# A change to a kernel

A Trainium2 kernel in raw Bass. Each change is traced through the code before it is run; then its result is given, and at the end why.

## The inputs

From the reference program:

~~~python
kernel_name = 'mk_early_fusion_d1_tok_img4096_r4_9c5c8c'
~~~

The reference program's inputs, by name, type and shape:

~~~text
x: float32 [16, 128, 64, 2]
txt: float32 [16, 77, 1024]
L0_tok_log_dt: float32 [128]
L0_tok_B: float32 [128, 64, 2]
L0_tok_inv_A_real: float32 [128, 64]
L0_tok_A_imag: float32 [128, 64]
L0_attn_Wqkv: float32 [1024, 1088]
L0_attn_Wo: float32 [1024, 1024]
L0_ffn_base_W: float32 [1024, 1024]
L0_ffn_base_b: float32 [1024]
L0_ffn_router_W: float32 [15, 1024]
L0_ffn_router_b: float32 [15]
L0_ffn_A: float32 [8, 16, 1024]
L0_ffn_B: float32 [8, 1024, 16]
L0_ffn_expert_map: int32 [15]
~~~

## The kernel

This version passes the check below. Parts that the changes do not touch are left out, as marked.

~~~python
import math
from contextlib import ExitStack
import numpy as np
import concourse.bass as bass
from concourse import mybir
F32, F32R, I32 = mybir.dt.float32, mybir.dt.float32r, mybir.dt.int32
ALU, ACT, AX = mybir.AluOpType, mybir.ActivationFunctionType, mybir.AxisListType
SEQS, CH, STATES = 16, 128, 64
TXT, DM = 77, 1024
S = CH + TXT
TOK = SEQS * S
HEADS, HD = 32, 32
KC = DM // 128
EXPERTS, RANK, ROUTES = 8, 16, 15
ER = EXPERTS * RANK
EPS = 1e-5
AH = DM // 128
ROUND = 1.5 * 2.0 ** 23
TWO_PI = 6.28318
HCH = 16
MIX_STEPS = CH // HCH
# ... lines 22 to 24 left out
SLOTS = 9
BANKS = 3
GH = 8
# ... lines 28 to 36 left out
NEWTON = 3
# ... lines 38 to 41 left out
def wait_apart(eng, sem, count, met, met_count=1):
# ... lines 43 to 48 left out
class Chain:
    def __init__(self, eng, sem, base=0, met=None):
        self.eng, self.sem, self.base, self.n, self.met = eng, sem, base, 0, met
    def issued(self, ins):
        self.n += 1
        ins.then_inc(self.sem, 1)
    def wait(self, apart=False):
        if apart:
            wait_apart(self.eng, self.sem, self.base + self.n, self.met)
        else:
            self.eng.wait_ge(self.sem, self.base + self.n)
    def done(self, ins, apart=False):
        self.n += 1
        ins.then_inc(self.sem, 1)
        if apart:
            wait_apart(self.eng, self.sem, self.base + self.n, self.met)
        else:
            self.eng.wait_ge(self.sem, self.base + self.n)
RSQRT_LINKS = 1 + 3 * NEWTON
def rsqrt_step(nc, k, y, v, t):
    if k == 0:
        return nc.vector.tensor_scalar(y.bitcast(I32), v.bitcast(I32), -0.5, RSQRT_GUESS, ALU.mult, ALU.add)
    if k % 3 == 1:
        return nc.vector.tensor_tensor(t, y, y, ALU.mult)
    if k % 3 == 2:
        return nc.vector.scalar_tensor_tensor(out=t, in0=t, scalar=-0.5, in1=v, op0=ALU.mult, op1=ALU.mult)
    return nc.vector.scalar_tensor_tensor(out=y, in0=t, scalar=1.5, in1=y, op0=ALU.add, op1=ALU.mult)
# ... lines 76 to 82 left out
    link(v.scalar_tensor_tensor(out=r, in0=n, scalar=-0.693359375, in1=x, op0=ALU.mult, op1=ALU.add))
    link(v.scalar_tensor_tensor(out=r, in0=n, scalar=0.693359375 - math.log(2.0), in1=r, op0=ALU.mult, op1=ALU.add))
    link(v.tensor_scalar(y, r, 1.0 / 5040, None, ALU.mult))
    for k in (6, 5, 4, 3, 2, 1):
        link(v.scalar_tensor_tensor(out=y, in0=y, scalar=1.0 / math.factorial(k), in1=r, op0=ALU.add, op1=ALU.mult))
    link(v.tensor_scalar(n.bitcast(I32), n, 2.0 ** 23, 127 * 2.0 ** 23, ALU.mult, ALU.add))
    link(v.scalar_tensor_tensor(out=y, in0=y, scalar=1.0, in1=n, op0=ALU.add, op1=ALU.mult))
def mixer_block(nc, ctx, io, W):
    def sb(name, shape, dt=F32):
        return ctx.enter_context(nc.sbuf_tensor(name, shape, dt))
    def sem(name):
        return ctx.enter_context(nc.semaphore(name))
    xre, xim = sb("xre", [128, CH, SEQS]), sb("xim", [128, CH, SEQS])
    par = sb("par", [128, 5, CH])
    bvals, avals, phase = sb("bvals", [128, 128]), sb("avals", [128, AH]), sb("phase", [128, 6])
    small = sb("small", [128, 6, CH])
    tab = sb("tab", [128, 4, CH, AH])
    turn_b, mag_b = (W["ht"][:, 2 * i:2 * i + 2, :].rearrange("p s d -> p (s d)").rearrange("p (h b) -> p h b", h=HCH) for i in range(2))
# ... lines 101 to 112 stand in the diff
    ph_ready, sin_ready, tab_ready = sem("ph_ready"), sem("sin_ready"), sem("tab_ready")
    frac_ready, wave_ready = sem("frac_ready"), sem("wave_ready")
    q_ready, x2_ready, x_ready = sem("q_ready"), sem("x2_ready"), sem("x_ready")
    mix_done, y_copied = sem("mix_done"), sem("y_copied")
    y_stored, w2_copied = sem("y_stored"), sem("w2_copied")
    LDT_IAR, BRE, BIM, AIM = par[:, 0:2], par[:, 2], par[:, 3], par[:, 4]
    DT, ARE, RE, TURNS, DRE, DIM_ = (small[:, i] for i in range(6))
    early = X2[:, 1].rearrange("p h a c -> p (h a c)")[:, 0:10 * CH].rearrange("p (i h) -> p i h", h=CH)
    TH, F_D, SIN1, SIN2, T0, T1, T2, T3, INV, T4 = (early[:, i] for i in range(10))
    DT_ARE, PAIR0, PAIR1 = small[:, 0:2], early[:, 4:6], early[:, 6:8]
    G1, G2 = tab[:, 0], tab[:, 3]
    PIECES = KC + 1
    h_rows = io["h_dram"].rearrange("(c s) (a b) -> a c s b", s=S, b=128)
    def piece(dst, k):
        return dst[:, k * DM:(k + 1) * DM]
# ... lines 128 to 133 stand in the diff
            halves = (slice(0, 64), slice(64, 128))
            sp.dma_start(par[:], io["par"]).then_inc(par_loaded, 16)
            for dst, name in ((bvals, "bvals"), (avals, "avals"), (phase, "phase")):
                sp.dma_start(dst[:], io[name]).then_inc(steps_loaded, 16)
            for dst, name in ((xre, "x_re"), (xim, "x_im")):
# ... lines 139 to 170 stand in the diff
                sp.dma_start(W["ht"][0:CH, 2 * c, :], io["h_dram"][c * S:c * S + CH, :]).then_inc(W["h_loaded"][2 * c], 16)
            sp.wait_ge(txt_copied, 16)
            sp.wait_ge(w2_copied, 32)
            sp.wait_ge(ident_loaded, 16)
        @block.scalar
        def _(act):
# ... lines 177 to 182 left out
            for i in (1, 2):
                act.wait_ge(ph_ready, 1 + i)
                nc.scalar.activation(tab[:, i], tab[:, i], ACT.Sin, scale=-TWO_PI, bias=phase[:, 2 * i + 1:2 * i + 2]).then_inc(sin_ready, 1)
# ... lines 186 to 189 left out
            def magnitudes(step):
                if step == 0:
# ... lines 192 to 206 stand in the diff
                elif step >= 2:
                    act.wait_ge(y_stored, STORED_STEP * (step - 1))
                for q in range(BANKS_STEP):
                    act.wait_ge(mix_done, step * BANKS_STEP + q + 1)
# ... lines 211 to 229 stand in the diff
            one = Chain(dve, chain)
            link, free = one.done, one.issued
            v = nc.vector
# ... lines 233 to 240 left out
            v.scalar_tensor_tensor(out=F_D, in0=F_D, scalar=ROUND, in1=TURNS, op0=ALU.subtract, op1=ALU.subtract).then_inc(ph_ready, 1)
            dve.wait_ge(steps_loaded, 16 * STEPS_LOADS)
            tb, ab = TURNS.unsqueeze(2).to_broadcast((128, CH, AH)), avals[:].unsqueeze(1).to_broadcast((128, CH, AH))
            link(v.tensor_tensor(tab[:, 0], tb, ab, ALU.mult))
            for i in (1, 2):
                link(v.tensor_scalar(tab[:, i], tab[:, 0], phase[:, 2 * i:2 * i + 1], ROUND, ALU.add, ALU.add))
                v.scalar_tensor_tensor(out=tab[:, i], in0=tab[:, i], scalar=ROUND, in1=tab[:, 0], op0=ALU.subtract, op1=ALU.subtract).then_inc(ph_ready, 1)
            dve.wait_ge(re_ready, 1)
# ... lines 249 to 255 stand in the diff
                    dve.wait_ge(frac_ready, step)
                link(v.tensor_tensor(turn_b[:], TURNS[:, hs].unsqueeze(2).to_broadcast((128, HCH, 128)),
                                     bvals[:].unsqueeze(1).to_broadcast((128, HCH, 128)), ALU.mult))
# ... lines 259 to 262 left out
                v.scalar_tensor_tensor(out=q, in0=q, scalar=ROUND, in1=turn_b[:], op0=ALU.subtract, op1=ALU.subtract).then_inc(frac_ready, 1)
# ... lines 264 to 293 left out
            def tables(part, link, free):
# ... lines 295 to 305 left out
                v.scalar_tensor_tensor(out=G2[:, hs], in0=td, scalar=-1.0, in1=te, op0=ALU.mult, op1=ALU.subtract).then_inc(tab_ready, 1)
            dve.wait_ge(sin_ready, 5)
            tables(0, link, free)
            for step in range(MIX_STEPS):
# ... lines 310 to 314 left out
                dve.wait_ge(tab_ready, 1 if step < MIX_STEPS // 2 else 2)
                if step == 0:
                    one.wait()
                    dve.wait_ge(x_loaded, 16 * X_LOADS)
                v.tensor_tensor(X[:, step % 2], xre[:, hs].unsqueeze(2).to_broadcast((128, HCH, AH, SEQS)),
# ... lines 320 to 349 stand in the diff
                    if j % 4 == 3:
                        last.then_inc(mix_done, 1)
def attention_block(nc, ctx, io, W):
    def sb(name, shape, dt=F32):
        return ctx.enter_context(nc.sbuf_tensor(name, shape, dt))
    def pb(name, shape):
        return ctx.enter_context(nc.psum_tensor(name, shape, F32))
    def sem(name):
        return ctx.enter_context(nc.semaphore(name))
# ... lines 359 to 361 left out
    ht = W["ht"]
# ... lines 363 to 373 left out
    P = sb("P", [128, 2, GH, CH + S])
# ... lines 375 to 382 left out
    const_loaded, const_ready = sem("att_const_loaded"), sem("att_const_ready")
    h_loaded = W["h_loaded"]
    chain = sem("att_dve_chain")
    xn_ready = sem("xn_ready")
# ... lines 387 to 398 left out
    ta_hi, ta_lo, half_done, half_read, res_stored = sem("ta_hi"), sem("ta_lo"), sem("half_done"), sem("half_read"), sem("res_stored")
# ... lines 400 to 402 left out
    MAIN = [("q", 0), ("q", 1), ("q", 2), "kv", ("q", 3), ("q", 4), ("q", 5), ("q", 6), ("q", 7)]
    Q_SLOT = [MAIN.index(("q", k)) for k in range(KC)]
    KV_SLOT = MAIN.index("kv")
    MAIN_BANK = [0, 1, 0, 1, 0, 1, 0, 1, 2]
    VT_BANK = 2
    V_SLOT = 6
    LN_SLOT = SLOTS - 1
    LN_AT, LN_BANK, FIRST_BANK = [0, 1, 3, 4, 6, 8, 10, 12], [0, 1, 0, 1, 1, 1, 1, 1], [i % BANKS for i in range(KC)]
    def ln_chunk(slot, i, after):
        at = (slot - LN_SLOT) % SLOTS * GH + i - after
        return LN_AT.index(at) if at in LN_AT else None
# ... lines 414 to 422 left out
    def att_unit(slot, lag):
        for back in range(2):
            if slot + back * SLOTS - lag in SCORE_SLOT:
                return back, SCORE_SLOT.index(slot + back * SLOTS - lag)
# ... lines 427 to 439 stand in the diff
        at = GH * slot + i - OUT_FROM - after
        return (at // KC, at % KC) if 0 <= at < HALVES * KC else (None, None)
    def part_of(w, n):
        if MAIN[n] == "kv":
            return w[:, KC * DM:(KC + 1) * DM].rearrange("p (k m) -> p k m", k=KC)
# ... lines 445 to 448 left out
    def half_of(x, half):
        return x[:, half * KC // 2:(half + 1) * KC // 2, :]
# ... lines 451 to 457 left out
        for slot in range(SLOTS):
# ... lines 459 to 467 left out
    with nc.Block() as block:
        @block.sync
        def _(sp):
            def load_h(p, s):
                c, t0, n = TILES[s]
                r0 = p * PT + (c * S + t0)
                sp.dma_start(ht[0:n, s, :], io["h_dram"][bass.ds(r0, n), :]).then_inc(h_loaded[s], 16)
            def stack_q(p, k):
                g, r = k // 2, k % 2
                wait_apart(sp, main_read, SLOTS * p + Q_SLOT[k] + 1, const_loaded, 32)
                wait_count(sp, scores_done, 64 * p + 16 * g - 16)
                for row, src in ((0, q_hi), (HD, q_hi), (2 * HD, q_lo)):
                    sp.dma_start(Qs[row:row + HD, g % 2, 4 * r:4 * r + 4, :].bitcast(F32),
                                 src[:, r, :].bitcast(F32)).then_inc(q_stacked[r], 16)
# ... lines 482 to 486 left out
            def load_wo(n):
                if n >= WO_RING:
                    sp.wait_ge(wo_lo, 2 * (n - WO_RING + 1))
                if MAIN[n] == "kv":
                    src = io["BT"].rearrange("p (k m) -> p k m", k=KC)
                else:
                    j = MAIN[n][1]
                    src = io["Wo"][j]
                sp.dma_start(wo_stage(n), src).then_inc(wo_loaded[n], 16)
            def load_at(t, par, done):
                sp.dma_start(W["at"][:, par], io["att_dram"].rearrange("(k p) t -> p k t", p=128)[:, :, t * 128:(t + 1) * 128]).then_inc(done, 16)
            def load_res(t):
                sp.dma_start(ht[:, RES_SLOT[t], :], io["h_dram"][t * 128:(t + 1) * 128, :]).then_inc(res_loaded[t], 16)
            def store_res(t):
                sp.wait_ge(half_read, 2 * t + 2)
                sp.dma_start(io["h_dram"][t * 128:(t + 1) * 128, :], ht[:, RES_SLOT[t], :]).then_inc(res_stored, 16)
            def body(p, first, last):
                for slot, main, sj, tj, aj in slots(p, first, last):
# ... lines 505 to 517 left out
                        for t in range(2):
                            load_at(t, t, ta_loaded[t])
                    if last is True and slot == 8:
# ... lines 521 to 538 stand in the diff
                    if slot == 0 and not first:
                        stack_q(p - 1, 7)
# ... lines 541 to 552 left out
        def _(pe):
            def scores(p, j, i):
                g, b = j // 2, j % 2
                if i == 0:
                    for q in q_stacked:
                        pe.wait_ge(q, 16 * STACKS * (4 * p + g + 1))
                    if j == 0:
                        pe.wait_ge(main_read, SLOTS * p + KV_SLOT + 1)
# ... lines 561 to 568 left out
            def turn(p, j, i):
# ... lines 570 to 572 left out
                bank, src = pt[i % 2], P[:, j % 2, i, :]
                nc.tensor.transpose(bank[:, 0:CH], src[:, 0:CH], ident[:])
                nc.tensor.transpose(bank[:, CH:S], src[0:TXT, CH:2 * CH], ident[0:TXT, 0:TXT])
                nc.tensor.transpose(bank[0:TXT, S:S + TXT], src[0:TXT, 2 * CH:CH + S],
                                    ident[0:TXT, 0:TXT]).then_inc(transposed, 1)
# ... lines 578 to 596 left out
            def turn_ln(p, i):
                banks = banks_of(p)
                if i == 0:
                    pe.wait_ge(xn_ready, 4 * p + 4)
                if banks[i] in banks[:i]:
                    pe.wait_ge(ln_read, KC * p + max(k for k in range(i) if banks[k] == banks[i]) + 1)
                else:
                    wait_count(pe, main_read, SLOTS * p - 2 + banks[i])
                for s, (c, t0, n) in enumerate(TILES):
                    at = c * S + t0
                    last = nc.tensor.transpose(pr[banks[i]][:, at:at + n], ht[0:n, s, i * 128:(i + 1) * 128], ident[0:n, 0:n])
                last.then_inc(ln_turned, 1)
            def turn_v(p):
                wait_apart(pe, main_read, SLOTS * p, const_ready)
# ... lines 611 to 615 left out
            def main_step(p, slot, what, i):
                if i == 0:
# ... lines 618 to 625 left out
                    else:
                        pe.wait_ge(main_read, SLOTS * p + slot - 1)
# ... lines 628 to 630 left out
                if what == "kv":
                    last = three(out, wkv, slice(0, 128), i)
                else:
                    last = three(out, wq, slice(128 * what[1], 128 * what[1] + 128), i)
                if i == KC - 1:
                    last.then_inc(main_done, 1)
            def out_step(half, k):
# ... lines 638 to 644 stand in the diff
                        pe.wait_ge(main_read, SLOTS * PAIRS - 2 + half)
                    else:
                        pe.wait_ge(half_read, half - BANKS + 1)
                cols = slice(512 * (half % 2), 512 * (half % 2) + 512)
                for m, (a, b) in enumerate(((0, 0), (0, 1), (1, 0))):
                    last = nc.tensor.matmul(pr[half % BANKS][:, 0:512], aT[t % 2][a][:, k, :], wq[b][:, k, cols],
# ... lines 651 to 670 left out
            pe.wait_ge(const_ready, 1)
# ... lines 672 to 675 left out
        def _(act):
            def exp_head(p, j, i):
                act.wait_ge(scores_biased, 64 * p + 8 * j + i + 1)
                for t, (rows, cols) in enumerate(((slice(0, CH), slice(0, CH)), (slice(0, TXT), slice(CH, CH + S)))):
                    at = (rows, j % 2, i // 4, t, slice(i % 4, i % 4 + 1))
# ... lines 681 to 683 left out
            def a_hi(t):
# ... lines 685 to 687 left out
                nc.scalar.activation(aT[t % 2][0], W["at"][:, t % 2], ACT.Copy).then_inc(ta_hi, 1)
            def hi_ln(p, i):
                act.wait_ge(ln_turned, KC * p + i + 1)
                nc.scalar.activation(xT[0][:, i, :], pr[banks_of(p)[i]][:, 0:PT], ACT.Copy).then_inc(ln_hi, 1)
            def hi_part(p, slot):
                what, src = MAIN[slot], pr[MAIN_BANK[slot]]
                act.wait_ge(main_done, SLOTS * p + slot + 1)
                if what == "kv":
# ... lines 696 to 700 left out
                    nc.scalar.activation(vT[96:128, :], src[96:128, 0:PT], ACT.Copy).then_inc(main_hi, 1)
                else:
                    k = what[1]
                    wait_count(act, q_stacked[k % 2], 16 * STACKS * (4 * p + k // 2))
                    nc.scalar.activation(q_hi[:, k % 2, :], src[:, 0:PT], ACT.Copy, scale=-SCALE).then_inc(main_hi, 1)
            def body(p, first, last):
                for slot, main, sj, tj, aj in slots(p, first, last):
                    for i in range(GH):
# ... lines 709 to 718 left out
                        if k is not None:
                            act.wait_ge(wo_loaded[k // 2], 16)
                            nc.scalar.activation(half_of(part_of(W["wq_hi"], k // 2), k % 2), half_of(wo_stage(k // 2), k % 2),
                                                 ACT.Copy).then_inc(wo_hi, 1)
                        if last is None and GH * slot + i in A_HI_AT:
                            a_hi(A_HI_AT.index(GH * slot + i))
                        if i == 6 and aj is not None:
# ... lines 726 to 728 left out
                            nc.scalar.activation(att[:, j % 2].rearrange("p c t -> p (c t)"), av[:, 0:2 * S], ACT.Copy).then_inc(att_copied, 1)
            act.wait_ge(const_ready, 1)
# ... lines 731 to 734 left out
        def _(pool):
            def body(p, first, last):
                for slot, main, sj, tj, aj in slots(p, first, last):
                    for unit, half in ((tj, 1), (sj, 0)):
# ... lines 739 to 741 left out
                        pool.wait_ge(recip_done, 16 * q + 2 * j + half + 1)
                        for t, (n, cols) in enumerate(((CH, slice(0, CH)), (TXT, slice(CH, CH + S)))):
                            w = P[0:n, j % 2, 4 * half:4 * half + 4, cols]
                            r = rden[0:n, j % 2, half, t, :].unsqueeze(2).to_broadcast((n, 4, cols.stop - cols.start))
                            lastp = nc.gpsimd.tensor_tensor(w, w, r, ALU.mult)
                        lastp.then_inc(probs_ready, 1)
# ... lines 748 to 753 stand in the diff
            visit(body)()
        RECIP_AT = (5, 2)
        LO_AT, KV_LO_AT = 1, 3
        STATS_AT, RSTD_RATE = 14, 1
        APPLY_AT, APPLY_EVERY = 38, 1
        CHAINS = 8 + 4 + 1 + RSQRT_LINKS
        @block.vector
        def _(dve):
            v = nc.vector
            def bias_head(p, j, i):
                wait_apart(dve, scores_done, 64 * p + 8 * j + i + 1, const_loaded, 32)
                for t, (n, cols, m) in enumerate(((CH, slice(0, CH), slice(CH, 2 * CH)), (TXT, slice(CH, CH + S), slice(0, S)))):
                    lastv = v.tensor_tensor_reduce(P[0:n, j % 2, i, cols], sc[i % 2][0:n, cols], mask[0:n, m], 1.0, 3.0e38,
                                                   ALU.add, ALU.min, nmax[0:n, j % 2, i // 4, t, i % 4:i % 4 + 1])
                lastv.then_inc(scores_biased, 1)
            def recip(p, j, half):
                dve.wait_ge(exp_done, 64 * p + 8 * j + 4 * half + 4)
                v.reciprocal(rden[:, j % 2, half], den[:, j % 2, half]).then_inc(recip_done, 1)
            def copy_turned(p, j, i):
                dve.wait_ge(transposed, 64 * p + 8 * j + i + 1)
# ... lines 774 to 782 stand in the diff
                dve.wait_ge(res_loaded[t], 16)
                v.tensor_tensor(ht[:, RES_SLOT[t], cols], pr[half % BANKS][:, 0:512], ht[:, RES_SLOT[t], cols], ALU.add).then_inc(half_read, 1)
            def lo_ln(p, i):
                dve.wait_ge(ln_hi, KC * p + i + 1)
                v.tensor_tensor(xT[1][:, i, :], pr[banks_of(p)[i]][:, 0:PT], xT[0][:, i, :].bitcast(F32), ALU.subtract).then_inc(ln_read, 1)
            def lo_part(p, slot):
                what, src = MAIN[slot], pr[MAIN_BANK[slot]]
                dve.wait_ge(main_hi, SLOTS * p + slot + 1)
                if what == "kv":
                    rows = src[HD:2 * HD, 0:PT].rearrange("p (b t) -> p b t", b=2)
                    for var in range(2):
                        at = Ks[HD:2 * HD, var, :, 0:S]
                        lastv = v.tensor_tensor(at, rows, at.bitcast(F32), ALU.subtract)
                    lastv.then_inc(main_read, 1)
                else:
                    k = what[1]
                    v.scalar_tensor_tensor(out=q_lo[:, k % 2, :], in0=src[:, 0:PT], scalar=-SCALE,
                                           in1=q_hi[:, k % 2, :].bitcast(F32), op0=ALU.mult, op1=ALU.subtract).then_inc(main_read, 1)
            def copy_v(p):
                dve.wait_ge(vt_turned, p + 1)
                wait_count(dve, av_done, 8 * p)
                src = pr[VT_BANK][:, 0:128].rearrange("p (b t d) -> p b t d", b=2, t=2)
                v.tensor_copy(V0[:], src[:, :, 0, :])
                v.tensor_copy(V1[0:TXT], src[0:TXT, :, 1, :]).then_inc(vt_read, 1)
            def ln_stats(p, step, link):
                s, part = step // 3, step % 3
                n = TILES[s][2]
                if part == 0:
                    dve.wait_ge(h_loaded[s], 16 * (p + 1))
                if part < 2:
                    link.issued(v.bn_stats(stats[0:n, s, part, :], ht[0:n, s, 512 * part:512 * part + 512]))
                else:
                    link.wait(apart=link.met is not None)
                    link.issued(v.bn_aggr(mv[0:n, s, :], stats[0:n, s].rearrange("p a b -> p (a b)")))
            def ln_rstd(step, link):
                link.wait()
                if step == 0:
# ... lines 820 to 831 stand in the diff
                    for i in range(GH):
                        chunk, pair = ln_chunk(slot, i, 2), ln_pair(p, slot, first, last)
                        if chunk is not None and pair is not None:
                            lo_ln(pair, chunk)
# ... lines 836 to 843 left out
                        k = wo_piece(last, slot, i, LO_AFTER)
                        if k is not None:
# ... lines 846 to 853 stand in the diff
                            recip(*tj, 1)
                        if i == RECIP_AT[0] and sj is not None:
                            recip(*sj, 0)
                        if last is False:
                            turn = GH * slot + i
# ... lines 859 to 867 left out
                        if turning is not None:
                            copy_turned(*turning, (i + 4) % GH)
            v.memset(den[:], 1.0)
            v.memset(mv[:], 1.0)
# ... lines 872 to 884 stand in the diff
                lo_ln(0, i)
            visit(body)()
def mlp_block(nc, ctx, io, W):
    def sb(name, shape, dt=F32):
        return ctx.enter_context(nc.sbuf_tensor(name, shape, dt))
    def pb(name):
        return ctx.enter_context(nc.psum_tensor(name, [128, 512], F32))
    def sem(name):
        return ctx.enter_context(nc.semaphore(name))
    ident = W["ident"]
    PIECES = KC + 2
    COLS = ARW + DM
    TURN_AT = 5
    CHUNKS = [(0, 390), (390, 780), (780, COLS)]
    w_hi, w_lo = sb("w2_hi", [128, KC, COLS], F32R), sb("w2_lo", [128, KC, COLS], F32R)
    def w2_part(w, k):
        if k < KC:
            return w[:, k, ARW:COLS]
        half = (k - KC) * KC // 2
# ... lines 904 to 907 left out
    def part(hi_lo, off, n, w):
# ... lines 909 to 912 left out
    base_b, rout_b = W["ht"][:, 3, :], sb("rout_b", [128, ROUTES])
    emap, emapf, sel_map = sb("emap", [128, ROUTES], I32), sb("emapf", [128, ROUTES]), sb("sel_map", [128, EXPERTS, ROUTES])
    at, a_loaded = W["at"], W["a_loaded"]
    aT = [sb("aT_hi", [128, 2, KC, 128], F32R), sb("aT_lo", [128, 2, KC, 128], F32R)]
# ... lines 917 to 926 left out
    OUT_AT = [(max(lo, ARW) - lo, slice(max(lo, ARW) - ARW, hi - ARW)) for lo, hi in CHUNKS]
    const_loaded, w_loaded = sem("mlp_const_loaded"), [sem(f"w2_loaded{i}") for i in range(PIECES)]
    hi_split, lo_split = sem("w2_hi_done"), sem("w2_lo_done")
    r_loaded = [sem("r_loaded0"), sem("r_loaded1")]
    a_hi, a_lo, wo_done, wo_read = sem("a_hi"), sem("a_lo"), sem("wo_done"), sem("wo_read")
# ... lines 932 to 935 left out
    base_done, first_read, out_ready, setup, chain = sem("base_done"), sem("b0_read"), sem("out_ready"), sem("mlp_setup"), sem("mlp_chain")
# ... lines 937 to 955 left out
    with nc.Block() as block:
        @block.sync
        def _(sp):
            def load_att(t, par, n):
                wait_count(sp, a_lo, t - 1)
                sp.dma_start(at[:, par, :, 0:n], io["att_dram"].rearrange("(k p) t -> p k t", p=128)[:, :, bass.ds(row0(t), n)]).then_inc(a_loaded[par], 16)
# ... lines 962 to 966 left out
            for k in range(PIECES):
                sp.dma_start(raw(k), srcs[k]).then_inc(w_loaded[k], 16)
# ... lines 969 to 972 left out
            def body(t, par, half_t, n, n1, n2):
                if n2 and attends(t + 2):
                    load_att(t + 2, par, n2)
                if n2 and not attends(t + 2):
                    if t + 2 == FULL:
                        sp.wait_ge(out_stored[par], 16 * half_t)
                    else:
                        sp.wait_ge(a_lo, t + 1)
# ... lines 981 to 1048 left out
        def _(act):
            def x_hi(t, n):
                for half in range(2):
                    act.wait_ge(xT_done, 2 * t + half + 1)
                    src = x_ps[half][:, :].rearrange("p (q t) -> p q t", q=4)[:, :, 0:n]
# ... lines 1054 to 1087 left out
        def _(dve):
# ... lines 1089 to 1107 left out
            def x_lo(t, n, half):
                dve.wait_ge(xT_hi, 2 * t + half + 1)
                src = x_ps[half][:, :].rearrange("p (q t) -> p q t", q=4)[:, :, 0:n]
                c = slice(4 * half, 4 * half + 4)
                v.tensor_tensor(xT[1][:, c, 0:n], src, xT[0][:, c, 0:n].bitcast(F32), ALU.subtract).then_inc(xT_lo, 1)
            def add_base(t, par, n, i):
                at_col, cols = OUT_AT[i]
# ... lines 1115 to 1134 left out
            def body(t, par, half_t, n, n1, n2):
# ... lines 1136 to 1142 left out
                v.tensor_tensor(zT[1][:, 0:n], z_ps[:, 0:n], zT[0][:, 0:n].bitcast(F32), ALU.subtract).then_inc(zT_lo, 1)
# ... lines 1144 to 1158 left out
            for k in range(PIECES):
                dve.wait_ge(hi_split, k + 1)
                v.tensor_tensor(w2_part(w_lo, k), raw(k), w2_part(w_hi, k).bitcast(F32), ALU.subtract).then_inc(lo_split, 1)
# ... lines 1162 to 1171 left out
def build(nc, io):
    with ExitStack() as whole:
        W = {"ident": whole.enter_context(nc.sbuf_tensor("ident", [128, 128], F32))}
        W["ht"] = whole.enter_context(nc.sbuf_tensor("ht", [128, 4, DM], F32))
        W["h_loaded"] = [whole.enter_context(nc.semaphore(f"h_loaded{i}")) for i in range(4)]
        for n in ("wq_hi", "wq_lo"):
            W[n] = whole.enter_context(nc.sbuf_tensor(n, [128, (KC + 1) * DM], F32R))
        with ExitStack() as ctx:
            mixer_block(nc, ctx, io, W)
        W["at"] = whole.enter_context(nc.sbuf_tensor("at", [128, 2, KC, 128], F32))
        W["a_loaded"] = [whole.enter_context(nc.semaphore(f"a_loaded{i}")) for i in range(2)]
# ... lines 1183 to 1193 left out
    for slot in range(2):
# ... lines 1195 to 1217 left out
def kernel(**inputs):
# ... lines 1219 to 1221 left out
    x, wqkv = g["x"], g["L0_attn_Wqkv"]
    arw = np.zeros((DM, 144), np.float32)
    arw[:, 0:ER] = g["L0_ffn_A"].reshape(ER, DM).T
    arw[:, ER:ER + ROUTES] = g["L0_ffn_router_W"].T
    laid = {
        "x_re": x[..., 0].transpose(2, 1, 0),
        "x_im": x[..., 1].transpose(2, 1, 0),
# ... lines 1229 to 1235 stand in the diff
        "router_b": g["L0_ffn_router_b"],
        "ARW": arw.reshape(KC, 128, 144).transpose(1, 0, 2),
        "BT": g["L0_ffn_B"].transpose(0, 2, 1).reshape(ER, DM),
# ... lines 1239 to 1242 left out
    arrays, io = {}, {}
    for name, a in laid.items():
        a = np.ascontiguousarray(a)
        arrays[f"in_{name}"] = a
# ... lines 1247 to 1252 stand in the diff
    build(nc, io)
    r = run_bass_kernel_spmd(nc, [arrays], core_ids=[0])
    return r.results[0]["out_0"].reshape(SEQS, S, DM)
~~~

## The check

Each version is built for the chip and then run in the instruction-level simulator with its race detector on. The run must end, and the outputs must be finite and agree with the reference within bounds. A version can fail by a data race, a semaphore race, a deadlock, NaN or inf, wrong values, a read of memory that it has not written, or a refusal by the build. The simulator fills memory that was never written with NaN and refuses most reads of bytes that still belong to an earlier tile.

## Change 1, to the kernel above

~~~diff
--- before.py
+++ after.py
@@ -101,12 +101,11 @@
     Q = sb("Q", [128, QRING, HCH, 128])
     X, X2 = sb("X", [128, 2, HCH, AH, SEQS]), sb("X2", [128, 2, HCH, AH, SEQS])
     Y = sb("Y", [128, 2, HCH, 128])
-    stage = sb("w_stage", [128, 2, DM])
     BANKS_STEP = HCH // 4
     ps = [ctx.enter_context(nc.psum_tensor(f"mix_ps{i}", [128, 4, 128], F32)) for i in range(2 * BANKS_STEP)]
     par_loaded, steps_loaded, x_loaded = sem("par_loaded"), sem("steps_loaded"), sem("x_loaded")
     ident_loaded, txt_copied = sem("ident_loaded"), sem("txt_copied")
-    w_loaded = [sem("w_loaded0"), sem("w_loaded1")]
+    w_loaded, wqkv_copied = [sem(f"w_loaded{i}") for i in range(3)], sem("wqkv_copied")
     w_hi, w_lo = sem("w_hi"), sem("w_lo")
     chain, mag_ready = sem("mix_dve_chain"), sem("mag_ready")
     re_ready, tanh_ready, base_turns = sem("re_ready"), sem("tanh_ready"), sem("base_turns")
@@ -128,6 +127,14 @@
     STORED_STEP = 16 * AH
     STEPS_LOADS, X_LOADS = 3, 4
     LAST, QUARTERS = MIX_STEPS - 1, 4
+    FINE = LAST - 1
+    Q_PARTS = FINE + 2 * QUARTERS
+    SP_LAST = 2
+    scratch = tab[:, 1].rearrange("p h a -> p (h a)")
+    st = scratch[:, 0:24].rearrange("p (c a b) -> p c a b", c=2, a=2)
+    mvt = scratch[:, 24:28].rearrange("p (c a) -> p c a", c=2)
+    rs, rt, ve = (scratch[:, 28 + 2 * i:30 + 2 * i] for i in range(3))
+    txt_done = sem("txt_done")
     with nc.Block() as block:
         @block.sync
         def _(sp):
@@ -139,32 +146,23 @@
                 for half in halves:
                     sp.dma_start(dst[half], io[name]).then_inc(x_loaded, 16)
             sp.dma_start(W["ident"][:], io["ident"]).then_inc(ident_loaded, 16)
-            def load_piece(k):
-                if k >= 2:
-                    sp.wait_ge(w_lo, k - 1)
-                if k < KC:
-                    sp.dma_start(stage[:, k % 2, :], io["Wqkv"][k * 128:(k + 1) * 128, 0:DM]).then_inc(w_loaded[k % 2], 64)
-                else:
-                    kv = stage[:, k % 2, :].rearrange("p (k m) -> p k m", m=128)
-                    src = io["Wqkv"][:, DM:DM + 2 * HD].rearrange("(k p) m -> p k m", p=128)
-                    for q in range(4):
-                        sp.dma_start(kv[:, :, q * HD:(q + 1) * HD],
-                                     src[:, :, (q // 3) * HD:(q // 3 + 1) * HD]).then_inc(w_loaded[k % 2], 16)
-            load_piece(0)
-            load_piece(1)
+            sp.dma_start(io["wqkv_dram"], io["Wqkv"]).then_inc(wqkv_copied, 16)
             sp.dma_start(io["h_dram"].rearrange("(c s) d -> c s d", s=S)[:, CH:S, :], io["txt"]).then_inc(txt_copied, 16)
             for step in range(MIX_STEPS):
-                if step + 2 < PIECES:
-                    load_piece(step + 2)
+                if step == 0:
+                    sp.wait_ge(wqkv_copied, 16)
+                    for n in range(PIECES // 3):
+                        cols = slice(3 * n * DM, (3 * n + 3) * DM)
+                        sp.dma_start(W["wq_lo"][:, cols].bitcast(F32), io["wqkv_dram"][:, cols]).then_inc(w_loaded[n], 16)
                 if step == 1:
                     for dst, name in (("base_dram", "base_WT"), ("arw_dram", "ARW")):
                         sp.dma_start(io[dst], io[name]).then_inc(w2_copied, 16)
-                if step == MIX_STEPS - 1:
-                    sp.wait_ge(q_ready, LAST + QUARTERS)
+                if step == FINE:
+                    sp.wait_ge(q_ready, Q_PARTS)
                     for c in range(2):
                         sp.dma_start(W["ht"][0:TXT, 2 * c + 1, :], io["txt"][c]).then_inc(W["h_loaded"][2 * c + 1], 16)
                 sp.wait_ge(y_copied, step + 1)
-                for a in range(AH if step < LAST else AH // 2):
+                for a in range(AH if step < LAST else SP_LAST):
                     sp.dma_start(h_rows[a][:, step * HCH:(step + 1) * HCH, :], Y[a * SEQS:(a + 1) * SEQS, step % 2]).then_inc(y_stored, 16)
             sp.wait_ge(y_stored, STORED_STEP * MIX_STEPS)
             for c in range(2):
@@ -192,15 +190,15 @@
                     act.wait_ge(ph_ready, 4)
                     nc.scalar.activation(tab[:, 3], tab[:, 3], ACT.Exp).then_inc(sin_ready, 1)
                 else:
-                    act.wait_ge(q_ready, step)
+                    act.wait_ge(q_ready, step if step < LAST else FINE + QUARTERS)
                 for j in range(HCH):
                     h = step * HCH + j
                     last = nc.scalar.activation(mag_b[:, j, :], bvals[:], ACT.Exp, scale=RE[:, h:h + 1])
                     if j == HCH - 1 or (step == LAST and j % 4 == 3):
                         last.then_inc(mag_ready, 1)
             def hi_piece(k):
-                act.wait_ge(w_loaded[k % 2], 64 * (k // 2 + 1))
-                nc.scalar.activation(piece(W["wq_hi"], k), stage[:, k % 2, :], ACT.Copy).then_inc(w_hi, 1)
+                act.wait_ge(w_loaded[k // 3], 16)
+                nc.scalar.activation(piece(W["wq_hi"], k), piece(W["wq_lo"], k).bitcast(F32), ACT.Copy).then_inc(w_hi, 1)
             def copy_out(step):
                 if step == 1:
                     act.wait_ge(tab_ready, 2)
@@ -211,19 +209,17 @@
                     last = nc.scalar.activation(Y[:, step % 2, 4 * q:4 * q + 4, :], ps[step % 2 * BANKS_STEP + q][:], ACT.Copy)
                 last.then_inc(y_copied, 1)
             for step in range(MIX_STEPS):
-                if step == LAST:
-                    hi_piece(PIECES - 1)
                 for part in ((wave, magnitudes) if step % 2 == 0 or step == LAST else (magnitudes, wave)):
                     part(step)
-                if step == 0:
-                    hi_piece(0)
-                if step < LAST:
-                    hi_piece(step + 1)
+                if 2 <= step < LAST:
+                    hi_piece(step - 2)
                 if step >= 1:
                     copy_out(step - 1)
+            for k in range(LAST - 2, PIECES):
+                hi_piece(k)
             copy_out(LAST)
             act.wait_ge(y_copied, MIX_STEPS)
-            for a in range(AH // 2, AH):
+            for a in range(SP_LAST, AH):
                 act.dma_start(h_rows[a][:, LAST * HCH:CH, :], Y[a * SEQS:(a + 1) * SEQS, LAST % 2]).then_inc(y_stored, 16)
         @block.vector
         def _(dve):
@@ -249,7 +245,7 @@
             v.tensor_tensor(tab[:, 3], RE.unsqueeze(2).to_broadcast((128, CH, AH)), ab, ALU.mult).then_inc(ph_ready, 1)
             def lo_piece(k):
                 dve.wait_ge(w_hi, k + 1)
-                v.tensor_tensor(piece(W["wq_lo"], k), stage[:, k % 2, :], piece(W["wq_hi"], k).bitcast(F32), ALU.subtract).then_inc(w_lo, 1)
+                v.tensor_tensor(piece(W["wq_lo"], k), piece(W["wq_lo"], k).bitcast(F32), piece(W["wq_hi"], k).bitcast(F32), ALU.subtract).then_inc(w_lo, 1)
             def fraction(step, link):
                 hs = slice(step * HCH, (step + 1) * HCH)
                 if step >= 1:
@@ -320,30 +316,42 @@
                                 G1[:, hs].unsqueeze(3).to_broadcast((128, HCH, AH, SEQS)), ALU.mult).then_inc(x_ready, 1)
                 v.tensor_tensor(X2[:, step % 2], xim[:, hs].unsqueeze(2).to_broadcast((128, HCH, AH, SEQS)),
                                 G2[:, hs].unsqueeze(3).to_broadcast((128, HCH, AH, SEQS)), ALU.mult).then_inc(x2_ready, 1)
-                lo_piece(step)
-                if step == LAST:
-                    lo_piece(PIECES - 1)
                 dve.wait_ge(wave_ready, step + 1)
-                for r in range(QUARTERS if step == LAST else 1):
-                    part = slice(4 * r, 4 * r + 4) if step == LAST else slice(0, HCH)
-                    dve.wait_ge(mag_ready, step + r + 1)
+                for r in range(QUARTERS if step >= FINE else 1):
+                    part = slice(4 * r, 4 * r + 4) if step >= FINE else slice(0, HCH)
+                    dve.wait_ge(mag_ready, (step + r if step == LAST else step) + 1)
                     v.tensor_tensor(Q[:, step % QRING, part], Q[:, step % QRING, part], mag_b[:, part], ALU.mult).then_inc(q_ready, 1)
                 if step == 0:
                     tables(1, link, free)
                     one.wait()
+            for k in range(PIECES):
+                lo_piece(k)
+            for c in range(2):
+                dve.wait_ge(W["h_loaded"][2 * c + 1], 16)
+                x = W["ht"][0:TXT, 2 * c + 1, :]
+                free(v.bn_stats(st[0:TXT, c, 0, :], x[:, 0:512]))
+                link(v.bn_stats(st[0:TXT, c, 1, :], x[:, 512:1024]))
+                link(v.bn_aggr(mvt[0:TXT, c, :], st[0:TXT, c].rearrange("p a b -> p (a b)")))
+            link(v.tensor_scalar(ve[0:TXT], mvt[0:TXT, :, 1], EPS, None, ALU.add))
+            for k in range(RSQRT_LINKS):
+                link(rsqrt_step(nc, k, rs[0:TXT], ve[0:TXT], rt[0:TXT]))
+            for c in range(2):
+                x = W["ht"][0:TXT, 2 * c + 1, :]
+                v.tensor_scalar(x, x, mvt[0:TXT, c, 0:1], rs[0:TXT, c:c + 1], ALU.subtract, ALU.mult).then_inc(txt_done, 1)
+            dve.wait_ge(txt_done, 2)
         @block.tensor
         def _(pe):
             for step in range(MIX_STEPS):
                 pe.wait_ge(x_ready, step + 1)
                 pe.wait_ge(x2_ready, step + 1)
-                if step < LAST:
+                if step < FINE:
                     pe.wait_ge(q_ready, step + 1)
                 if step >= 2:
                     pe.wait_ge(y_copied, step - 1)
                 for j in range(HCH):
                     out = ps[step % 2 * BANKS_STEP + j // 4][:, j % 4, :]
-                    if step == LAST and j % 4 == 0:
-                        pe.wait_ge(q_ready, step + j // 4 + 1)
+                    if step >= FINE and j % 4 == 0:
+                        pe.wait_ge(q_ready, FINE + (step - FINE) * QUARTERS + j // 4 + 1)
                     for x, first in ((X, True), (X2, False)):
                         last = nc.tensor.matmul(out, x[:, step % 2, j].rearrange("p a c -> p (a c)"),
                                                 Q[:, step % QRING, j, :], start=first, stop=not first)
@@ -427,13 +435,13 @@
         return None
     WO_PIECES = len(MAIN)
     WO_RING = 4
-    SPLIT_AT = [GH * (n + 2) + 2 + 3 * h for n in range(7) for h in range(2)] + [GH * SLOTS + 2 * n for n in range(4)]
+    SPLIT_AT = [GH * (n + 1) + 4 + 3 * h for n in range(WO_PIECES - 1) for h in range(2)] + [GH * SLOTS + 1, GH * SLOTS + 3]
     LO_AFTER = 2
     def wo_piece(last, slot, i, after=0):
         turn = GH * slot + i - after + (GH * SLOTS if last is None else 0)
         return SPLIT_AT.index(turn) if last in (True, None) and turn in SPLIT_AT else None
     OUT_FROM, HALVES = 4, 2 * EARLY
-    A_HI_AT, A_LO_AT = [0, 12, 28], [1, 14, 30]
+    A_HI_AT, A_LO_AT = [0, 12, 28], [2, 14, 30]
     RES_SLOT = [1, 2, 3]
     aT = [[w[:, :, r * 128:(r + 1) * 128] for w in xT] for r in range(2)]
     def out_half(slot, i, after=0):
@@ -521,18 +529,18 @@
                         sp.wait_ge(wo_lo, 12)
                         load_res(0)
                     if last is None and slot == 1:
-                        sp.wait_ge(ta_lo, 1)
+                        sp.wait_ge(ta_lo, 2)
                         load_at(2, 0, ta_loaded[2])
                         sp.wait_ge(wo_lo, 16)
                         for t in (1, 2):
                             load_res(t)
                     if last is None and slot == 3:
                         store_res(0)
-                        sp.wait_ge(ta_lo, 2)
+                        sp.wait_ge(ta_lo, 4)
                         load_at(EARLY + 1, 1, W["a_loaded"][1])
                     if last is None and slot == 5:
                         store_res(1)
-                        sp.wait_ge(ta_lo, 3)
+                        sp.wait_ge(ta_lo, 6)
                         load_at(EARLY, 0, W["a_loaded"][0])
                     if main is not None and slot >= 1 and isinstance(MAIN[slot - 1], tuple):
                         stack_q(p, MAIN[slot - 1][1])
@@ -638,7 +646,7 @@
                 t = half // 2
                 if k == 0:
                     if half % 2 == 0:
-                        pe.wait_ge(ta_lo, t + 1)
+                        pe.wait_ge(ta_lo, 2 * t + 2)
                     if half < 2:
                         pe.wait_ge(wo_lo, (10, 2 * WO_PIECES)[half])
                     if half < BANKS:
@@ -748,6 +756,7 @@
             nc.gpsimd.memset(Ks[:].bitcast(F32), 0.0).then_inc(rows_ready, 1)
             pool.wait_ge(rows_ready, 1)
             pool.wait_ge(const_loaded, 32)
+            pool.wait_ge(xn_ready, 4)
             nc.gpsimd.tensor_copy(Ks[96:100], crow[96:100, 16:16 + 4 * (S + 1)].rearrange("p (v b t) -> p v b t", v=2, b=2)).then_inc(rows_ready, 1)
             nc.gpsimd.tensor_copy(Qs[96:100].rearrange("p s h t -> p (s h) t"),
                                   crow[96:100, 0:16].unsqueeze(2).to_broadcast((4, 16, PT))).then_inc(rows_ready, 1)
@@ -774,9 +783,10 @@
                 if i == 0:
                     wait_count(dve, av_done, 8 * p + j - 1)
                 v.tensor_copy(PTR[:, j % 2, i, :], pt[i % 2][:, 0:S + TXT]).then_inc(pT_copied, 1)
-            def a_lo(t):
+            def a_lo(t, half):
                 dve.wait_ge(ta_hi, t + 1)
-                v.tensor_tensor(aT[t % 2][1], W["at"][:, t % 2], aT[t % 2][0].bitcast(F32), ALU.subtract).then_inc(ta_lo, 1)
+                v.tensor_tensor(half_of(aT[t % 2][1], half), half_of(W["at"][:, t % 2], half), half_of(aT[t % 2][0], half).bitcast(F32),
+                                ALU.subtract).then_inc(ta_lo, 1)
             def add_half(half):
                 t, cols = half // 2, slice(512 * (half % 2), 512 * (half % 2) + 512)
                 dve.wait_ge(half_done, half + 1)
@@ -820,12 +830,12 @@
                     link.issued(v.tensor_scalar(veps[:], mv[:, :, 1], EPS, None, ALU.add))
                 else:
                     link.issued(rsqrt_step(nc, step - 1, rstd[:], veps[:], rtmp[:]))
-            def ln_apply(p, s, link):
+            def ln_apply(p, s, link, tiles=1):
                 n = TILES[s][2]
                 if s == 0:
                     link.wait()
                 v.tensor_scalar(ht[0:n, s, :], ht[0:n, s, :], mv[0:n, s, 0:1], rstd[0:n, s:s + 1],
-                                ALU.subtract, ALU.mult).then_inc(xn_ready, 1)
+                                ALU.subtract, ALU.mult).then_inc(xn_ready, tiles)
             def body(p, first, last):
                 link = Chain(dve, chain, CHAINS * (p + 1) if last is False else 0, const_ready)
                 for slot, main, sj, tj, aj in slots(p, first, last):
@@ -846,8 +856,9 @@
                             dve.wait_ge(wo_hi, k + 1)
                             hi, lo = (half_of(part_of(W[w], k // 2), k % 2) for w in ("wq_hi", "wq_lo"))
                             v.tensor_tensor(lo, half_of(wo_stage(k // 2), k % 2), hi.bitcast(F32), ALU.subtract).then_inc(wo_lo, 1)
-                        if last is None and GH * slot + i in A_LO_AT:
-                            a_lo(A_LO_AT.index(GH * slot + i))
+                        for half in range(2):
+                            if last is None and GH * slot + i - half in A_LO_AT:
+                                a_lo(A_LO_AT.index(GH * slot + i - half), half)
                         if last is None and out_half(slot, i, 1)[1] == KC - 1:
                             add_half(out_half(slot, i, 1)[0])
                         if i == RECIP_AT[1] and tj is not None:
@@ -872,13 +883,13 @@
             for bank in pt:
                 v.memset(bank[:, 0:S + TXT], 0.0)
             link = Chain(dve, chain)
-            for s in (1, 3, 0, 2):
+            for s in (0, 2):
                 for part in range(3):
                     ln_stats(0, 3 * s + part, link)
             for step in range(RSQRT_LINKS + 1):
                 ln_rstd(step, link)
-            for s in range(4):
-                ln_apply(0, s, link)
+            for s in (0, 2):
+                ln_apply(0, s, link, 2)
             dve.wait_ge(const_loaded, 32)
             v.memset(PTR[:, 0, 0, 0:1], 0.0).then_inc(const_ready, 1)
             for i in range(KC):
@@ -1229,7 +1240,9 @@
         "txt": g["txt"],
         "par": np.concatenate([np.stack([np.broadcast_to(g["L0_tok_log_dt"], (64, CH)), g["L0_tok_inv_A_real"].T,
                                          g["L0_tok_B"][..., 0].T, g["L0_tok_B"][..., 1].T, g["L0_tok_A_imag"].T], 1)] * 2, 0),
-        "Wqkv": np.concatenate([wqkv[:, 0:DM].reshape(DM, KC, 4, HD).transpose(0, 1, 3, 2).reshape(DM, DM), wqkv[:, DM:]], 1),
+        "Wqkv": np.concatenate([wqkv[:, 0:DM].reshape(KC, 128, KC, 4, HD).transpose(1, 0, 2, 4, 3).reshape(128, KC * DM),
+                                wqkv[:, [*[DM + i % HD for i in range(3 * HD)], *range(DM + HD, DM + 2 * HD)]]
+                                .reshape(KC, 128, 128).transpose(1, 0, 2).reshape(128, DM)], 1),
         "Wo": g["L0_attn_Wo"].reshape(KC, 128, KC, 128).transpose(2, 1, 0, 3),
         "base_WT": g["L0_ffn_base_W"].T,
         "base_b": g["L0_ffn_base_b"],
@@ -1247,6 +1260,7 @@
         io[name] = nc.dram_tensor(f"in_{name}", a.shape, mybir.dt.from_np(a.dtype), kind="ExternalInput").ap()
     io["h_dram"] = nc.dram_tensor("h_dram", (TOK, DM), F32, kind="Internal").ap()
     io["att_dram"] = nc.dram_tensor("att_dram", (DM, TOK), F32, kind="Internal").ap()
+    io["wqkv_dram"] = nc.dram_tensor("wqkv_dram", (128, (KC + 1) * DM), F32, kind="Internal").ap()
     io["base_dram"] = nc.dram_tensor("base_dram", (DM, DM), F32, kind="Internal").ap()
     io["arw_dram"] = nc.dram_tensor("arw_dram", (128, KC, ARW), F32, kind="Internal").ap()
     io["out"] = nc.dram_tensor("out_0", (TOK, DM), F32, kind="ExternalOutput").ap()
~~~

### Trace

1. Hunks in the order of the diff.
- Mixer declarations: `stage` and two `w_loaded` go; three `w_loaded` and `wqkv_copied` come.
- Mixer constants: `FINE` = 6, `Q_PARTS` = 6 + 8 = 14, `SP_LAST` = 2, scratch views on `tab[:, 1]`, `txt_done`.
- Mixer sync: Wqkv goes DRAM to `wqkv_dram`, then into `wq_lo`; the text load moves to step 6; the last stores split 2/6.
- Mixer scalar: `q_ready` wait of `magnitudes`, `hi_piece` source, order of the pieces, stores from 2.
- Mixer vector: `lo_piece` in place and after the loop; quarters in steps 6 and 7; LayerNorm of the text rows in `ht` slots 1 and 3.
- Mixer tensor: quarter waits from step 6.
- Attention: `SPLIT_AT`, `A_LO_AT`, `ta_lo` counts, `half < 2` context, a pool wait on `xn_ready`, `a_lo` in halves, `ln_apply(..., tiles)`, and first-pair statistics for `s in (0, 2)` only.
- Host: layout of Wqkv, new internal tensor.

2. Weight staging. `wqkv_dram` is (128, 9·1024); the host array is 8192 + 1024 columns, so shapes match. SP waits `wqkv_copied` 16, then three loads of 3072 columns raise `w_loaded[0..2]`. `hi_piece(k)` waits `w_loaded[k // 3]`, 16: k=0 on 0, k=4 on 1, k=8 on 2. It reads `piece(W["wq_lo"], k).bitcast(F32)`, whose 4 bytes per element match F32R. `lo_piece` waits `w_hi >= k + 1` before the in-place subtract, so the scalar read precedes the overwrite. ACT issues pieces 0..4 in steps 2..6 and `range(LAST - 2, PIECES)` = 5..8. All nine appear once, in order.

3. Counts of `q_ready`. Steps 0..5 give 6, step 6 gives 7..10, step 7 gives 11..14. PE waits `FINE + (step - FINE) * QUARTERS + j // 4 + 1`: 7..10 at step 6 and 11..14 at step 7. ACT `magnitudes(7)` waits 10, when every read of `mag_b` for step 6 is over. `mag_ready` is 7 after step 6 and 8..11 in step 7; DVE waits 7 for all quarters of step 6 and `step + r + 1` = 8..11 in step 7. These agree.

4. Does SP stop itself by waiting for 14 at step 6, before it has stored step 6? The 14th part needs `magnitudes(7)`, which ACT issues before `copy_out(6)`. ACT's prior `copy_out(5)` needs `y_stored` of `STORED_STEP * 4`, steps 0..3, and SP has already stored step 5 when it reaches step 6. `copy_out(6)` needs steps 0..4. No cycle there.

5. Does the text load overwrite live `turn_b` or `mag_b`? Slots 1 and 3 of `ht` are the second halves of those views. `q_ready` 14 comes after the last product with `mag_b`; the last read of `turn_b` raises `frac_ready`, on which the wave that DVE awaits before its product depends. The load is safe by `sp.wait_ge(q_ready, Q_PARTS)`.

6. Text LayerNorm. `st` takes 2·2·6 = 24 floats, `mvt` 4, the three others 2 each, ending at 34 of 1024. `tab[:, 1]` feeds the printed Sin activations and the tables; `tables(1, link, free)` is followed by `one.wait()` in step 0, so scratch reuse comes later. Each `link` waits for the whole chain, which covers the `free` statistics before `bn_aggr`; the Vector page of the Trainium skill names such a semaphore as a cure for stale same-engine reads. The applies raise `txt_done`, and DVE waits for 2 before leaving the block. Every operand starts at partition 0, so the quadrant rule is met.

7. Stores: steps 0..6 give 8 DMAs each, the last step 2 from SP and 6 from ACT, so `STORED_STEP * MIX_STEPS` is still reached.

8. Attention start: `ln_apply(0, s, link, 2)` for s = 0 and 2 brings `xn_ready` to 4, what PE's `4 * p + 4` and the new pool wait need. DVE reaches those applies from memsets and `h_loaded[0]`, `h_loaded[2]`; no printed step there waits on `rows_ready`, so the pool wait closes no loop. An increment of 2 by a compute instruction is unusual: the overview of the Trainium skill says compute semaphores go by 1. Whether the builder enforces it is not shown, so this stays a small possibility of a refusal.

9. The chain semaphore of the attention block. Which increments does `att_dve_chain` get before the first pair loop? `ln_stats` calls `link.issued` for parts 0, 1 and 2; `ln_rstd` once per step for `RSQRT_LINKS + 1` steps. With NEWTON = 3, `RSQRT_LINKS` = 10, hence 11 steps. Before the change: 4 slots × 3 + 11 = 23. After it: 2 slots × 3 + 11 = 17.

10. Who counts on 23? `CHAINS = 8 + 4 + 1 + RSQRT_LINKS` = 23, printed and in no hunk. `body` opens with `link = Chain(dve, chain, CHAINS * (p + 1) if last is False else 0, const_ready)`. For p = 0 with `last is False` the base is 23, while the semaphore stands at 17. The constant agreed exactly with the old start, so no unseen increment was part of the balance.

11. The trip for pair 0, which normalises pair 1. `ln_stats(1, ...)` issues two `bn_stats`, so `n` = 2 and the semaphore reads 19. Part 2 calls `link.wait(apart=link.met is not None)`, and `met` is `const_ready`, so `wait_apart(self.eng, self.sem, self.base + self.n, self.met)` asks for 25. The lines driving `ln_stats` in `body` are left out; issuing more statistics first raises both sides alike. The difference stays 6. The only engine that raises this semaphore is DVE, and it is the one waiting. The mixer uses a different semaphore, `mix_dve_chain`, so its extra `link` calls cannot make up the six. The wait never ends.

12. Could a left-out line repair it? The helper body of `wait_apart` is not printed, but its arguments are a semaphore and a count; `Chain.wait` passes the absolute count. A chain that was six short would have needed a changed constant or base, and neither is in the diff.

13. Remaining places, briefly. `SPLIT_AT` has 8·2 + 2 = 18 entries, the largest early one 64 + 4 + 3 = 71, below 72, so it ascends. `a_lo` runs at turns 2/3, 14/15, 30/31 and gives `ta_lo` 6; the waits ask 2, 4, 6 on SP and `2 * t + 2` on PE. These agree and all come in the last rounds, after the stall.

14. Weighing. The mixer closes in memory order and counts. The increment of 2 is a doubt about a build rule only. The six missing chain increments stop DVE in the first pair on every schedule, with PE, ACT, Pool and SP then waiting behind it. The forecast is a hang.

Verdict before the run: it deadlocks (chance of passing: 4 in 100).

### Result

The version failed with a semaphore race.

~~~text
SemaphoreRace: Activation (I-255) waits for semaphore $130 y_stored >= 128, which can be met by SP (I-68) (incremented it to 16), SP (I-69) (incremented it to 32), SP (I-70) (incremented it to 48), SP (I-71) (incremented it to 64), SP (I-72) (incremented it to 80), SP (I-73) (incremented it to 96), SP (I-74) (incremented it to 112), SP (I-75) (incremented it to 128) and also by SP (I-79) (incremented it to 144), SP (I-80) (incremented it to 160), SP (I-81) (incremented it to 176), SP (I-82) (incremented it to 192), SP (I-83) (incremented it to 208), SP (I-84) (incremented it to 224), SP (I-85) (incremented it to 240), SP (I-86) (incremented it to 256): on hardware the wait may pass after either.
~~~

## Trying a fix

The message says that `copy_out(2)` on ACT waits `y_stored` >= 128 for step 0's eight stores, but step 1's eight stores can also meet it. Those need only `y_copied` 2, raised by `copy_out(1)`, before the wait. Formerly `load_piece(3)` queued behind step 0's stores, and `hi_piece(3)` awaited it before `copy_out(1)`; its strongly ordered completion likely ordered the two store groups. Removing the per-step loads removed that link, for every later step too. SP must await the earlier stores itself. Step 7 needs no such wait, and there ACT's own six increments could meet it. Steps 9 to 11 also hold: the start now raises `att_dve_chain` 17 times, so the base needs six less than `CHAINS * (p + 1)`.

~~~diff
--- before.py
+++ after.py
@@ -162,4 +162,6 @@
                     for c in range(2):
                         sp.dma_start(W["ht"][0:TXT, 2 * c + 1, :], io["txt"][c]).then_inc(W["h_loaded"][2 * c + 1], 16)
+                if 1 <= step < LAST:
+                    sp.wait_ge(y_stored, STORED_STEP * step)
                 sp.wait_ge(y_copied, step + 1)
                 for a in range(AH if step < LAST else SP_LAST):
@@ -838,5 +840,5 @@
                                 ALU.subtract, ALU.mult).then_inc(xn_ready, tiles)
             def body(p, first, last):
-                link = Chain(dve, chain, CHAINS * (p + 1) if last is False else 0, const_ready)
+                link = Chain(dve, chain, CHAINS * (p + 1) - 2 * 3 if last is False else 0, const_ready)
                 for slot, main, sj, tj, aj in slots(p, first, last):
                     for i in range(GH):
~~~

Each SP wait counts every store issued so far, so later stores follow the increments that ACT counts. At step 7, `copy_out(7)` awaits 768, which SP awaited before step 6's stores; ACT's stores follow that wait. No cycle arises, since earlier stores need nothing later. The corrected base gives 17 for pair 0 and grows by 23 per pair. Left-out attention lines and the moved Wo pieces may still hide a race. Chance of passing: 77 in 100.

The patched version passed the check.

The pass confirms that the store waits remove the race, though the patched version was not run on a chip. The patch cures the fault with more order than needed: SP now awaits step s-1's stores before issuing step s's, for s from 1 to 6, so those groups no longer overlap. One semaphore per `Y` slot would keep that overlap. The change's new loads and quarters stay. No run tested the base correction alone.

## Why change 1 failed

The deciding rule is on the Trainium skill's DMA page: two DMAs in flight that share a semaphore can meet a wait early. An uncounted increment that could make up the count is safe only if ordered after the wait or after the counted increments. Crediting the removed per-step loads with that order rests on the strong order of a DMA's semaphore increment behind the earlier writes of its engine, not on same-queue completion order; no message shows that this link carried the order. Hardware could store wrong rows (not run): ACT could overwrite `Y` slot 0 while a step-0 store still reads it.

The trace in hindsight. Step 7 went wrong by omission: it only totalled the stores ("so `STORED_STEP * MIX_STEPS` is still reached"). Step 4 likewise took "`y_stored` of `STORED_STEP * 4`, steps 0..3" to mean those very stores. Neither asked which increments could make up the count. Step 2 checked the new loads but never listed the orderings lost with `load_piece`. The printed SP loop, with `sp.wait_ge(y_copied, step + 1)` as the only gate before the stores of step 1, and `copy_out` with no wait on `y_stored` for steps 0 and 1, showed two groups in flight.

Steps 9 to 11 found a separate fault, and their arithmetic holds. The hang was never shown by a run, since the mixer's race was reported first and the patched version mends both: its `- 2 * 3` brings the base to 17. Step 14's "closes in memory order and counts" is false for the mixer. Step 8's doubt falls away: the patched version leaves `ln_apply(0, s, link, 2)` unchanged and passes.

To carry over. When a change removes or moves DMA loads, list which completions the other engines observed through them, then check for each wait on a semaphore shared by successive DMA groups whether the next group can already be in flight.
